# A change to a kernel

A Trainium2 kernel in raw Bass. Each change is traced through the code before it is run; then its result is given, and at the end why.

## The inputs

From the reference program:

~~~python
kernel_name = 'mk_adj_ffn_d1_adj_r2_bff4db'
_drawn_inputs = setup_inputs
def setup_inputs(seed: int=0):
    np.random.seed(seed)
    _w = jnp.asarray
    def _rec_inputs():
        import jax
        import jax.numpy as jnp
        _gk = jax.random.key(seed)
        x = -0.0002928 + 1 * jax.random.normal(jax.random.fold_in(_gk, 1), (64, 128, 128), jnp.float32)
        _w = (1.0 + jnp.arange(128, dtype=jnp.float32)) ** (-0.5)
        _w = _w / _w.mean()
        _pij = jnp.clip(0.03125 * _w[:, None] * _w[None, :], 0.0, 1.0)
        _a = jax.random.uniform(jax.random.fold_in(_gk, 2), (64, 128, 128)) < _pij
        adj = _a.astype(jnp.int32)
        return (x, adj)
    x, adj = _rec_inputs()
    def _L0_gnn_setup():
        import jax, jax.numpy as jnp
        import numpy as np
        ALPHA = 0.2
        NEG_BIG = -9000000000000000.0
        key = jax.random.key(seed)
        k1, k2, k3, k4 = jax.random.split(key, 4)
        B, N, Fin, Fout = (8, 1024, 128, 128)
        h = jax.random.normal(k1, (B, N, Fin), dtype=jnp.float32)
        adj = jax.random.randint(k2, (B, N, N), 0, 2, dtype=jnp.int32)
        gain = 1.414
        limW = gain * np.sqrt(6.0 / (Fin + Fout))
        W = jax.random.uniform(k3, (Fin, Fout), dtype=jnp.float32, minval=-limW, maxval=limW)
        lima = gain * np.sqrt(6.0 / (2 * Fout + 1))
        a = jax.random.uniform(k4, (2 * Fout, 1), dtype=jnp.float32, minval=-lima, maxval=lima)
        return {'h': h, 'adj': adj, 'W': W, 'a': a}
    _L0_gnn_all = _L0_gnn_setup()
    _L0_gnn_in = {k: v for k, v in _L0_gnn_all.items() if k in ('W', 'a')}
    del _L0_gnn_all
    def _L0_ffn_setup():
        import jax, jax.numpy as jnp
        import numpy as np
        D_MODEL = 128
        N_EXPERTS = 16
        HIDDEN = 256
        SCALE = 0.02
        key = jax.random.key(seed)
        ks = jax.random.split(key, 5)
        x = jax.random.normal(ks[0], (4, 4096, D_MODEL), dtype=jnp.float32)
        gate_w = jax.random.normal(ks[1], (D_MODEL, N_EXPERTS), dtype=jnp.float32) * SCALE
        gate_b = jnp.zeros((N_EXPERTS,), dtype=jnp.float32)
        w1 = jax.random.normal(ks[2], (N_EXPERTS, D_MODEL, HIDDEN), dtype=jnp.float32) * SCALE
        w2 = jax.random.normal(ks[3], (N_EXPERTS, D_MODEL, HIDDEN), dtype=jnp.float32) * SCALE
        w3 = jax.random.normal(ks[4], (N_EXPERTS, HIDDEN, D_MODEL), dtype=jnp.float32) * SCALE
        return {'x': x, 'gate_w': gate_w, 'gate_b': gate_b, 'w1': w1, 'w2': w2, 'w3': w3}
    _L0_ffn_all = _L0_ffn_setup()
    _L0_ffn_in = {k: v for k, v in _L0_ffn_all.items() if k in ('gate_w', 'gate_b', 'w1', 'w2', 'w3')}
    del _L0_ffn_all
    return {'x': x, 'adj': adj, 'L0_gnn_W': _L0_gnn_in['W'], 'L0_gnn_a': _L0_gnn_in['a'], 'L0_ffn_gate_w': _L0_ffn_in['gate_w'], 'L0_ffn_gate_b': _L0_ffn_in['gate_b'], 'L0_ffn_w1': _L0_ffn_in['w1'], 'L0_ffn_w2': _L0_ffn_in['w2'], 'L0_ffn_w3': _L0_ffn_in['w3']}
def setup_inputs(seed=0):
    import zlib
    import numpy as np
    out = dict(_drawn_inputs(seed))
    spreads = {'L0_ffn_gate_b': (0.0, 0.8)}
    factors = {'L0_ffn_gate_w': 8.0, 'L0_ffn_w1': 8.0, 'L0_ffn_w2': 8.0, 'L0_ffn_w3': 8.0}
    for name, (base, spread) in spreads.items():
        noise = np.random.default_rng([zlib.crc32(name.encode()), seed]).standard_normal(out[name].shape)
        drawn = base * np.exp(spread * noise) if base else spread * noise
        out[name] = jnp.asarray(drawn.astype(out[name].dtype))
    for name, factor in factors.items():
        out[name] = (out[name] * factor).astype(out[name].dtype)
    return out
~~~

## The kernel

This version passes the check below. Parts that the changes do not touch are left out, as marked.

~~~python
from contextlib import ExitStack
import concourse.bass as bass
from concourse import mybir
F32 = mybir.dt.float32
F32R = mybir.dt.float32r
F16 = mybir.dt.float16
BF16 = mybir.dt.bfloat16
I32 = mybir.dt.int32
U32 = mybir.dt.uint32
ALU = mybir.AluOpType
ACT = mybir.ActivationFunctionType
AX_X = mybir.AxisListType.X
P = 128
EPS = 1e-5
ALPHA = 0.2
NEG_BIG = -9000000000000000.0
def gnn_moe_kernel(nc, x, adj, gnn_w, gnn_a, gate_w, gate_b, w1, w2, w3, out):
    B, N, D = x.shape
    E, _, H = w1.shape
    assert N == P and D == P and H == 2 * P and E == 16
    Q = 4
    GROUPS = B // Q
    A = 4
    TOKENS = B * N
    K = 2
    REGION = TOKENS + P
    assert REGION % P == 0
    NOWHERE = K * TOKENS
    ROW = D + 4
    U = 16
    TILES = -(-(K * TOKENS // P + E - 1) // U) * U
    COUNT_BASE = REGION // P
    rows_dram = nc.dram_tensor("dispatched_rows", [E * REGION + P, ROW], F32).ap()
    result_dram = nc.dram_tensor("expert_results", [K * TOKENS, D], F32).ap()
    ctx = ExitStack()
    with ctx:
        def sb(name, shape, dt):
            return ctx.enter_context(nc.sbuf_tensor(name, shape, dt))
        def sem(name):
            return ctx.enter_context(nc.semaphore(name))
        bank = [ctx.enter_context(nc.psum_tensor(f"bank{i}", [P, 512], F32)) for i in range(8)]
        hT_ps, z_ps, wh_ps, pT_ps, o_ps, h2T_ps, logit_ps, rank_ps = bank
        xT_ps, mlp_ps, gT_ps, y_ps = bank[0:2], bank[2:4], bank[4:6], bank[6:8]
        x_all = sb("x_all", [P, B * D], F32)
        W = 4 * H
        w12_split = sb("w12_split", [P, E * W], F32R)
        w3s = sb("w3s", [P, E * 2 * D], F32)
        ident = sb("ident", [P, P], F32)
        ident_b = sb("ident_b", [P, P], BF16)
        before = sb("before", [P, P], F16)
        ones_h = sb("ones_h", [P, P], F16)
        ones_row = sb("ones_row", [1, P], F32)
        expert_no = sb("expert_no", [P, E], F32)
        dest_all = sb("dest_all", [P, K, B], I32)
# ... lines 55 to 74 left out
        rstd = sb("rstd", [P, 2 * Q], F32)
        shift = sb("shift", [P, 2 * Q], F32)
# ... lines 77 to 88 left out
        pre = sb("pre", [P, Q * D], F32)
        pay = sb("pay", [P, 2, K, Q, ROW], F32)
        h2T = sb("h2T", [P, Q * N], F32)
        logits = sb("logits", [P, Q, E], F32)
        top = sb("top", [P, Q, 8], F32)
        top_i = sb("top_i", [P, Q, 8], U32)
        gap = sb("gap", [P, B], F32)
        chosen = sb("chosen", [P, K, Q, E], F32)
        chosen_h = sb("chosen_h", [P, Q, E], F16)
        group_n = sb("group_n", [P, E], F32)
        count = sb("count", [P, E], F16)
        rank_of = sb("rank_of", [P, K, Q, E], F32)
        pos_f = sb("pos_f", [P, K, Q], F32)
        pos = sb("pos", [P, 2, K, Q], I32)
        gate = sb("gate", [P, K, B], F32)
        exp_gap = sb("exp_gap", [P, B], F32)
# ... lines 105 to 127 left out
        S = 4
# ... lines 129 to 131 left out
        gnn_in = sem("gnn_in")
        gate_in = sem("gate_in")
        adj_in = [sem(f"adj_in{i}") for i in range(A)]
        w12_in = sem("w12_in")
        w3_in = sem("w3_in")
        scattered = [[sem(f"scattered{i}_{k}") for k in range(K)] for i in range(2)]
        filled = sem("filled")
# ... lines 139 to 149 left out
        w12_hi_done = sem("w12_hi_done")
        w12_lo_done = sem("w12_lo_done")
# ... lines 152 to 154 left out
        h_done = sem("h_done")
        hT_done = sem("hT_done")
# ... lines 157 to 173 left out
        logit_done = sem("logit_done")
        chosen_done = sem("chosen_done")
        rank_done = sem("rank_done")
        count_done = sem("count_done")
        pos_done = sem("pos_done")
        ln_done = sem("ln_done")
        rs1_done = sem("rs1_done")
        rs2_done = sem("rs2_done")
        r_done = sem("r_done")
        rstd_done = sem("rstd_done")
        x_stats_done = sem("x_stats_done")
        x2_stats_done = sem("x2_stats_done")
        inv_done = sem("inv_done")
        pre_done = sem("pre_done")
        logit_copied = sem("logit_copied")
        top_done = sem("top_done")
        top_i_done = sem("top_i_done")
        gap_done = sem("gap_done")
        each_chosen = sem("each_chosen")
        group_n_done = sem("group_n_done")
        rank_of_done = sem("rank_of_done")
        pos_f_done = sem("pos_f_done")
        total_done = sem("total_done")
        end_done = sem("end_done")
        tab_step = sem("tab_step")
# ... lines 199 to 216 left out
        def wait(eng, s, value):
            if not isinstance(value, int) or value > 0:
                eng.wait_ge(s, value)
        def wait_apart(eng, *counts):
            if all(isinstance(n, int) for _, n in counts):
                for s, n in counts:
                    wait(eng, s, n)
                return
            counts = [(s, n if isinstance(n, int) else eng.to_reg(n)) for s, n in counts]
            eng.wait_ge(pool_const, 2)
            for s, n in counts:
                wait(eng, s, n)
        def valid(n, end):
            return not isinstance(n, int) or 0 <= n < end
        def iterations(eng, body):
            for it in range(-2, GROUPS + 3):
                body(it, it % 2)
        def tiles(eng, body):
            body(-1, U - 2)
            body(-1, U - 1)
            for j in range(U):
                body(0, j)
            with eng.Fori(1, TILES // U - 1) as trip:
                for j in range(U):
                    body(trip, j)
            for j in range(U):
                body(TILES // U - 1, j)
            for j in range(2):
                body(TILES // U, j)
        def tile_at(trip, j, ahead):
            trip, j = trip + (j + ahead) // U, (j + ahead) % U
            return trip * U + j, trip, j
        def slot_sent(g, slot):
            return 8 * Q * (g - slot)
        def cols(t, g, n=Q * D):
            return t[:, bass.ds(g * n, n)]
        def fill_up(eng, first, end):
            ends = [eng.alloc_register(f"end{e}") for e in range(first, end)]
            eng.wait_ge(end_done, 1)
            eng.reg_load(ends, end_i[0:1, first:end])
            for reg in ends:
                row = eng.snap(reg, donate=True, min_val=0, max_val=E * REGION - P)
                eng.dma_start(rows_dram[bass.ds(row, P), :], zero_rows[:, :]).then_inc(filled, 16)
        block = ctx.enter_context(nc.Block())
        @block.sync
        def _(sp):
            x_v = x.rearrange("b n f -> n b f")
            adj_v = adj.rearrange("b n m -> n b m")
            def load_x(g):
                sp.dma_start(x_all[:, g * Q * D:(g + 1) * Q * D].rearrange("p (q f) -> p q f", q=Q),
                             x_v[:, g * Q:(g + 1) * Q, :]).then_inc(x_in[g % A], 16)
            def load_adj(g):
                wait(sp, mask_done, g - A + 1)
                sp.dma_start(adj_s[:, g % A, :].rearrange("p (q m) -> p q m", q=Q),
                             adj_v[:, g * Q:(g + 1) * Q, :]).then_inc(adj_in[g % A], 16)
            def load_weights(e):
                for k, w in enumerate((w1, w2)):
                    sp.dma_start(w12_split[:, e * W + (2 + k) * H:e * W + (3 + k) * H].bitcast(F32),
                                 w[e, :, :]).then_inc(w12_in, 16)
                sp.dma_start(w3s[:, e * (2 * D):(e + 1) * (2 * D)].rearrange("p (c d) -> p c d", c=2),
                             w3[e, :, :].rearrange("(c p) d -> p c d", c=2)).then_inc(w3_in, 16)
            load_x(0)
            sp.dma_start(gw[:, :], gnn_w).then_inc(gnn_in, 16)
            sp.dma_start(a_col[:, :], gnn_a.rearrange("(k f) o -> f (k o)", k=2),
                         allow_slow_non_contiguous=True).then_inc(gnn_in, 16)
            load_adj(0)
            load_x(1)
# ... lines 284 to 302 left out
            def first_row(trip, j):
                return sp.value_load(table_r[j:j + 1, bass.ds(trip, 1)], min_val=0, max_val=E * REGION)
            def load_rows(first, trip, j):
                wait(sp, y_out[j], trip * 16)
                sp.dma_start(rows[:, j, :], rows_dram[bass.ds(first, P), :]).then_inc(rows_in[j], 16)
            AHEAD = 3
# ... lines 309 to 321 left out
            def load_res(g, s):
                wait(sp, sum_done, g - S + 1)
                for k in range(K):
                    sp.dma_start(res[:, s, k, :].rearrange("p (q d) -> p q d", q=Q),
                                 res_v[:, k, bass.ds(g * Q, Q), :]).then_inc(res_in[s][k], 16)
            for s in range(S):
                load_res(s, s)
# ... lines 329 to 333 left out
        def _(pool):
            nc.gpsimd.memset(ident[:, :], 0.0)
            nc.gpsimd.memset(ones_h[:, :], 1.0)
            nc.gpsimd.memset(before[:, :], 1.0).then_inc(pool_const, 1)
            pool.wait_ge(pool_const, 1)
            nc.gpsimd.affine_select(out=ident[:, :], in_=ident[:, :], compare_op=ALU.not_equal, fill=1.0,
                                    base=0, pattern=[[-1, P]], channel_multiplier=1)
            nc.gpsimd.affine_select(out=before[:, :], in_=before[:, :], compare_op=ALU.is_gt, fill=0.0,
                                    base=0, pattern=[[1, P]], channel_multiplier=-1)
            nc.gpsimd.iota(expert_no[:, :], [[1, E]], base=0, channel_multiplier=0,
                           allow_small_or_imprecise_dtypes=True)
            nc.gpsimd.iota(tile_no[:, :], [[1, U]], base=0, channel_multiplier=U,
                           allow_small_or_imprecise_dtypes=True)
            nc.gpsimd.iota(dest_all[:, :, :], [[TOKENS, K], [N, B]], base=0, channel_multiplier=1)
            nc.gpsimd.iota(count[:, :], [[COUNT_BASE, E]], base=0, channel_multiplier=0,
                           allow_small_or_imprecise_dtypes=True).then_inc(pool_const, 1)
            def scatter(g, slot):
                wait_apart(pool, (pos_done, g + 1),
                           (pay1_done, g + 1))
                for k in range(K):
                    for q in range(Q):
                        nc.gpsimd.indirect_dma_start(
                            out=rows_dram, out_offset=bass.IndirectOffsetOnAxis(
                                ap=pos[:, slot, k, q:q + 1].bitcast(U32), axis=0),
                            in_=pay[:, slot, k, q, :], in_offset=None,
                        ).then_inc(scattered[slot][k], 16)
            with pool.Fori(0, GROUPS // 2) as pair:
                scatter(pair * 2, 0)
                scatter(pair * 2 + 1, 1)
            def send_y(trip, j):
                wait_apart(pool, (y_copied, trip * U + (j + 1)))
                nc.gpsimd.indirect_dma_start(
                    out=result_dram, out_offset=bass.IndirectOffsetOnAxis(
                        ap=rows[:, j, D:D + 1].bitcast(U32), axis=0),
                    in_=y[:, j, :], in_offset=None, bounds_check=NOWHERE - 1, oob_is_err=False,
                ).then_inc(y_out[j], 16)
            with pool.Fori(0, TILES // U) as trip:
                for j in range(U):
                    send_y(trip, j)
            with pool.Fori(0, GROUPS // S) as trip:
                for s in range(S):
                    g = trip * S + s
                    pool.wait_ge(gated[0], g + 1)
                    nc.gpsimd.tensor_tensor(cols(x_all, g), cols(x_all, g), res[:, s, 0, :], ALU.add)\
                        .then_inc(first_added, 1)
        @block.tensor
        def _(pe):
            pe.wait_ge(pool_const, 2)
            pe.wait_ge(gnn_in, 32)
            nc.tensor.transpose(hT_ps[:, 0:P], gw[:, :], ident[:, :]).then_inc(gwT_done, 1)
            pe.wait_ge(gwT_copied, 1)
            pe.wait_ge(a_spread, 1)
            for k in range(2):
                last = nc.tensor.matmul(z_ps[:, k * P:(k + 1) * P], gwT[:, :], a_rep[:, k, :], start=True, stop=True)
            last.then_inc(wa_done, 1)
            pe.wait_ge(wa_copied, 1)
            def body(it, s):
                g = it
                if valid(g, GROUPS):
                    pe.wait_ge(h_done, g + 1)
                    wait(pe, hT_copied, g)
                    for q in range(Q):
                        last = nc.tensor.transpose(hT_ps[:, q * N:(q + 1) * N], h[:, q * D:(q + 1) * D], ident[:, :])
                    last.then_inc(hT_done, 1)
                g = it - 2
                if valid(g, GROUPS):
# ... lines 400 to 427 left out
                if valid(g, GROUPS):
# ... lines 429 to 432 left out
                    nc.tensor.matmul(z_ps[:, :], ident_b[:, :], mask[:, s, :], start=False, stop=True,
                                     skip_group_check=True).then_inc(z_done, 1)
                g = it - 3
                if valid(g, GROUPS):
                    if isinstance(g, int) and g == 0:
                        pe.wait_ge(gate_in, 16 * (1 + Q))
                    pe.wait_ge(h2T_copied, g + 1)
                    wait(pe, logit_copied, g)
                    nc.tensor.matmul(logit_ps[:, 0:Q * E], ones_row[:, :], bias_row[:, :, :], start=True, stop=False,
                                     skip_group_check=True)
                    for q in range(Q):
# ... lines 444 to 452 left out
                    last.then_inc(wh_done, 1)
                g = it - 3
                if valid(g, GROUPS):
                    pe.wait_ge(chosen_done, g + 1)
                    wait(pe, count_done, g)
                    wait(pe, rank_of_done, g)
                    nc.tensor.matmul(rank_ps[:, 0:Q * E], before[:, :], chosen_h[:, :, :], start=True, stop=False,
                                     skip_group_check=True)
                    nc.tensor.matmul(rank_ps[:, 0:Q * E], ones_h[:, :], count[:, :].unsqueeze(1).to_broadcast([P, Q, E]),
                                     start=False, stop=False, skip_group_check=True)
                    for r in range(1, Q):
                        last = nc.tensor.matmul(rank_ps[:, r * E:Q * E], ones_h[:, :], chosen_h[:, 0:Q - r, :],
                                                start=False, stop=(r == Q - 1), skip_group_check=True)
                    last.then_inc(rank_done, 1)
            iterations(pe, body)
            pe.wait_ge(count_done, GROUPS)
            pe.wait_ge(pos_done, GROUPS)
            nc.tensor.matmul(rank_ps[:, 0:E], ones_h[:, :], count[:, :], start=True, stop=True).then_inc(total_done, 1)
            pe.wait_ge(tab_done, 1)
            for k in range(2):
                last = nc.tensor.transpose(logit_ps[0:U, k * P:(k + 1) * P], tab3[:, k, :], ident[:, :])
            last.then_inc(tabT_done, 1)
            pe.wait_ge(table_done, 1)
            pe.wait_ge(w12_lo_done, E)
            pe.wait_ge(w3_in, 16 * E)
            expert_reg = [pe.alloc_register(f"expert{j}") for j in range(U)]
            expert = {}
            def load_expert(trip, j):
                pe.reg_load(expert_reg[j], table_e[j:j + 1, bass.ds(trip, 1)])
            def read_expert(j):
                expert[j] = pe.snap(expert_reg[j], min_val=0, max_val=E - 1)
            load_expert(0, 0)
            def tile(trip, j):
                n, tr, m = tile_at(trip, j, 2)
                if valid(n, TILES):
                    pe.wait_ge(rows_in[m], tr * 16 + 16)
                    nc.tensor.transpose(xT_ps[m % 2][:, 0:P], rows[:, m, 0:D], ident[:, :]).then_inc(xT_done, 1)
                n, tr, m = tile_at(trip, j, -2)
                if valid(n, TILES):
                    if j < 3:
                        read_expert(m)
                    w = w3s[:, bass.ds(expert[m] * (2 * D), 2 * D)]
                    pe.wait_ge(hidT_copied, n + 1)
                    wait(pe, y_copied, n - 1)
                    for c in range(2):
                        last = nc.tensor.matmul(y_ps[m % 2][:, 0:D], hidT[:, m % 2, c * P:(c + 1) * P],
                                                w[:, c * D:(c + 1) * D], start=(c == 0), stop=(c == 1))
                    last.then_inc(y_done, 1)
                n, tr, m = tile_at(trip, j, -1)
                if valid(n, TILES):
                    pe.wait_ge(hid_done, n + 1)
                    for c in range(2):
                        last = nc.tensor.transpose(gT_ps[m % 2][:, c * P:(c + 1) * P],
                                                   hid[:, m % 2, c * P:(c + 1) * P], ident[:, :])
                    last.then_inc(hidT_done, 1)
                n, tr, m = tile_at(trip, j, 1)
                if valid(n, TILES):
                    read_expert(m)
                    w = w12_split[:, bass.ds(expert[m] * W, W)]
                    pe.wait_ge(xT_lo_done, n + 1)
                    for k, (rows_part, w_part) in enumerate(((xT_hi, 0), (xT_lo, 0), (xT_hi, 2 * H))):
                        last = nc.tensor.matmul(mlp_ps[m % 2][:, :], rows_part[:, m % 2, :], w[:, w_part:w_part + 2 * H],
                                                start=(k == 0), stop=(k == 2))
                    last.then_inc(mlp_done, 1)
                n, tr, m = tile_at(trip, j, 2)
                if valid(n, TILES) and not (isinstance(n, int) and n == 0):
                    load_expert(tr, m)
            tiles(pe, tile)
        @block.scalar
        def _(act):
# ... lines 523 to 527 left out
            def body(it, s):
                g = it
                if valid(g, GROUPS):
                    act.wait_ge(hT_done, g + 1)
                    wait(act, wh_done, g)
                    nc.scalar.activation(hT[:, :], hT_ps[:, :], ACT.Copy).then_inc(hT_copied, 1)
                g = it - 1
                if valid(g, GROUPS):
                    act.wait_ge(e_done, g + 1)
                    wait(act, pT_done, g)
                    for q in range(Q):
                        last = nc.scalar.activation(prob[:, q * N:(q + 1) * N], neg_e[:, q * N:(q + 1) * N], ACT.Exp,
                                                    bias=neg_max[:, 1 - s, q:q + 1], scale=-1.0,
                                                    accum_out=row_sum[:, 1 - s, q:q + 1])
                    last.then_inc(prob_done, 1)
                g = it - 2
                if valid(g, GROUPS):
                    act.wait_ge(v_done, g + 1)
                    wait(act, x2_done, g)
                    nc.scalar.activation(exp_v[:, :], v1m[:, :], ACT.Exp, bias=ones_e[:, 0:1]).then_inc(exp_done, 1)
                g = it - 3
                if valid(g, GROUPS):
                    act.wait_ge(h2T_done, g + 1)
                    wait(act, logit_done, g)
                    nc.scalar.activation(h2T[:, :], h2T_ps[:, :], ACT.Copy).then_inc(h2T_copied, 1)
                g = it - 1
                if valid(g, GROUPS):
                    act.wait_ge(pT_done, g + 1)
                    wait(act, o_done, g)
                    nc.scalar.activation(probT[:, :], pT_ps[:, :], ACT.Copy).then_inc(pT_copied, 1)
                g = it
                if valid(g, GROUPS):
                    act.wait_ge(z_done, g + 1)
                    wait(act, e_done, g)
                    nc.scalar.activation(relu_z[:, :], z_ps[:, :], ACT.Relu, scale=1 / ALPHA - 1).then_inc(relu_done, 1)
                if valid(it + 2, GROUPS) or valid(it - 2, GROUPS):
                    act.wait_ge(stats_done, it + 3)
                    nc.scalar.activation(lnv[:, :], mv[:, :, 1], ACT.Ln, bias=eps_col[:, 0:1]).then_inc(ln_done, 1)
                    act.wait_ge(ln_done, it + 3)
                    nc.scalar.activation(rs0[:, :], lnv[:, :], ACT.Exp, scale=-0.5).then_inc(rs_done, 1)
                g = it
                if valid(g, GROUPS):
                    act.wait_ge(wh_done, g + 1)
                    wait(act, o_done, g - 1)
                    nc.scalar.activation(wh[:, s, :], wh_ps[:, :], ACT.Copy, bias=-1.0).then_inc(wh_copied, 1)
                g = it - 2
                if valid(g, GROUPS):
                    counts = [(rstd_done, g + 5)]
                    if not isinstance(g, int) or g >= 2:
                        counts += [(scattered[s][0], slot_sent(g, s))]
                    wait_apart(act, *counts)
                    for q in range(Q):
                        last = nc.scalar.activation(pay[:, s, 0, q, 0:D], x_all[:, bass.ds(g * (Q * D) + q * D, D)],
                                                    ACT.Identity, bias=shift[:, q:q + 1], scale=rstd[:, q:q + 1])
                    last.then_inc(pay0_done, 1)
            iterations(act, body)
            act.wait_ge(w12_in, 32 * E)
            for e in range(E):
                nc.scalar.activation(w12_split[:, e * W:e * W + 2 * H],
                                     w12_split[:, e * W + 2 * H:(e + 1) * W].bitcast(F32), ACT.Copy).then_inc(w12_hi_done, 1)
            act.wait_ge(gap_done, GROUPS)
            nc.scalar.activation(exp_gap[:, :], gap[:, :], ACT.Exp).then_inc(gap_exp, 1)
            fill_up(act, E // 2, E)
            nc.scalar.preload_act_table_set("silu_and_others")
            def tile(trip, j):
                n, tr, m = tile_at(trip, j, 0)
                if valid(n, TILES):
                    act.wait_ge(mlp_done, n + 1)
                    wait(act, hid_done, n - 1)
                    nc.scalar.activation(silu[:, m % 2, :], mlp_ps[m % 2][:, 0:H], ACT.Silu).then_inc(silu_done, 1)
                n, tr, m = tile_at(trip, j, 2)
                if valid(n, TILES):
                    act.wait_ge(xT_done, n + 1)
                    wait(act, mlp_done, n - 1)
                    nc.scalar.activation(xT_hi[:, m % 2, :], xT_ps[m % 2][:, 0:P], ACT.Copy).then_inc(xT_hi_done, 1)
                n, tr, m = tile_at(trip, j, -2)
                if valid(n, TILES):
                    act.wait_ge(y_done, n + 1)
                    wait(act, y_out[m], tr * 16)
                    nc.scalar.activation(y[:, m, :], y_ps[m % 2][:, 0:D], ACT.Copy).then_inc(y_copied, 1)
# ... lines 608 to 614 left out
        def _(dve):
# ... lines 616 to 629 left out
            def body(it, s):
# ... lines 631 to 644 left out
                if valid(m, GROUPS):
                    dve.wait_ge(adj_in[m % A], m // A * 16 + 16)
                    wait(dve, z_done, m - 1)
                    nc.vector.tensor_scalar(mask[:, 1 - s, :], adj_s[:, m % A, :], 0, NEG_BIG, ALU.is_le, ALU.mult)\
                        .then_inc(mask_done, 1)
                    dve.wait_ge(rstd_done, m + 1)
                    wait(dve, hT_done, m)
                    for q in range(Q):
                        last = nc.vector.tensor_scalar(h[:, q * D:(q + 1) * D],
                                                       x_all[:, m * (Q * D) + q * D:m * (Q * D) + (q + 1) * D],
                                                       rstd[:, Q + q:Q + q + 1], shift[:, Q + q:Q + q + 1],
                                                       ALU.mult, ALU.add)
                    last.then_inc(h_done, 1)
                if valid(g, GROUPS):
                    dve.wait_ge(v_done, g + 1)
                    nc.vector.scalar_tensor_tensor(pre[:, :], v1m[:, :], -1.0, xg, ALU.max, ALU.add).then_inc(pre_done, 1)
                g = it - 3
                if valid(g, GROUPS):
# ... lines 663 to 700 left out
                g = it - 3
                if valid(g, GROUPS):
                    dve.wait_ge(logit_done, g + 1)
                    nc.vector.tensor_copy(logits[:, :, :], logit_ps[:, 0:Q * E]).then_inc(logit_copied, 1)
                    wait_apart(dve, (logit_copied, g + 1))
                    for q in range(Q):
                        last = nc.vector.max(top[:, q, :], logits[:, q, :])
                    last.then_inc(top_done, 1)
                    wait_apart(dve, (top_done, g + 1))
                    for q in range(Q):
                        last = nc.vector.max_index(top_i[:, q, :], top[:, q, :], logits[:, q, :])
                    last.then_inc(top_i_done, 1)
                if newton:
                    dve.wait_ge(rs_done, it + 3)
                    nc.vector.scalar_tensor_tensor(rs1[:, :], mv[:, :, 1], EPS, rs0[:, :], ALU.add, ALU.mult)\
                        .then_inc(rs1_done, 1)
                if valid(g, GROUPS):
                    dve.wait_ge(top_i_done, g + 1)
                    nc.vector.tensor_tensor(
                        chosen[:, :, :, :],
# ... lines 721 to 730 left out
                if newton:
                    dve.wait_ge(rs2_done, it + 3)
                    wait(dve, pay0_done, it - 2)
                    if valid(it + 1, GROUPS):
                        wait(dve, h_done, it + 2)
                    nc.vector.scalar_tensor_tensor(rstd[:, :], rs2[:, :], 1.5, rs0[:, :], ALU.add, ALU.mult)\
                        .then_inc(r_done, 1)
                if valid(g, GROUPS):
                    dve.wait_ge(each_chosen, g + 1)
                    wait(dve, rank_done, g)
                    nc.vector.tensor_tensor(chosen_h[:, :, :], chosen[:, 0, :, :], chosen[:, 1, :, :], ALU.add)\
                        .then_inc(chosen_done, 1)
                if newton:
                    dve.wait_ge(r_done, it + 3)
                    nc.vector.scalar_tensor_tensor(shift[:, :], mv[:, :, 0], -1.0, rstd[:, :], ALU.mult, ALU.mult)\
                        .then_inc(rstd_done, 1)
                if valid(g, GROUPS):
                    dve.wait_ge(chosen_done, g + 1)
                    nc.vector.tensor_reduce(group_n[:, :], chosen_h[:, :, :].rearrange("p q e -> p e q"),
                                            AX_X, ALU.add).then_inc(group_n_done, 1)
                g = it
                if valid(g, GROUPS):
                    wait_apart(dve, (relu_done, g + 1),
# ... lines 754 to 756 left out
                            neg_e[:, q * N:(q + 1) * N], z_ps[:, q * N:(q + 1) * N], relu_z[:, q * N:(q + 1) * N],
                            -ALPHA, 3.0e38, ALU.add, ALU.min, neg_max[:, s, q:q + 1])
                    last.then_inc(e_done, 1)
                g = it - 3
                if valid(g, GROUPS):
                    dve.wait_ge(rank_done, g + 1)
                    nc.vector.tensor_tensor(
                        rank_of[:, :, :, :],
                        rank_ps[:, 0:Q * E].rearrange("p (q e) -> p q e", q=Q).unsqueeze(1).to_broadcast([P, K, Q, E]),
                        chosen[:, :, :, :], ALU.mult).then_inc(rank_of_done, 1)
                    dve.wait_ge(group_n_done, g + 1)
                    nc.vector.tensor_tensor(count[:, :], count[:, :], group_n[:, :], ALU.add).then_inc(count_done, 1)
                    dve.wait_ge(rank_of_done, g + 1)
                    nc.vector.tensor_reduce(pos_f[:, :, :], rank_of[:, :, :, :], AX_X, ALU.add).then_inc(pos_f_done, 1)
                    dve.wait_ge(pos_f_done, g + 1)
                    nc.vector.tensor_copy(pos[:, 1 - s, :, :], pos_f[:, :, :]).then_inc(pos_done, 1)
            iterations(dve, body)
            dve.wait_ge(total_done, 1)
            nc.vector.tensor_copy(end_i[:, :], rank_ps[:, 0:E]).then_inc(end_done, 1)
            nc.vector.scalar_tensor_tensor(cnt_i[:, :], rank_ps[:, 0:E], float(P - 1), region_no[:, :],
                                           ALU.add, ALU.subtract).then_inc(tab_step, 1)
            dve.wait_ge(tab_step, 1)
            nc.vector.tensor_scalar(ntile_i[:, :], cnt_i[:, :], 7, None, ALU.arith_shift_right).then_inc(tab_step, 1)
# ... lines 780 to 802 left out
            nc.vector.tensor_copy(table_e[:, :], logit_ps[0:U, 0:P])
            nc.vector.tensor_copy(table_r[:, :], logit_ps[0:U, P:2 * P]).then_inc(table_done, 1)
            dve.wait_ge(gap_exp, 1)
            nc.vector.tensor_scalar(gden[:, :], exp_gap[:, :], 1.0, None, ALU.add).then_inc(gate_step, 1)
            dve.wait_ge(gate_step, 1)
            nc.vector.reciprocal(gate[:, 0, :], gden[:, :]).then_inc(gate_step, 1)
            dve.wait_ge(gate_step, 2)
            nc.vector.tensor_tensor(gate[:, 1, :], exp_gap[:, :], gate[:, 0, :], ALU.mult).then_inc(gate_step, 1)
            for e in range(E):
                dve.wait_ge(w12_hi_done, e + 1)
                lo = w12_split[:, e * W + 2 * H:(e + 1) * W]
                nc.vector.tensor_tensor(lo, lo.bitcast(F32), w12_split[:, e * W:e * W + 2 * H].bitcast(F32),
                                        ALU.subtract).then_inc(w12_lo_done, 1)
            def tile(trip, j):
                n, tr, m = tile_at(trip, j, 0)
                if valid(n, TILES):
                    dve.wait_ge(silu_done, n + 1)
                    wait(dve, hidT_done, n - 1)
                    nc.vector.tensor_tensor(hid[:, m % 2, :], silu[:, m % 2, :], mlp_ps[m % 2][:, H:2 * H], ALU.mult)\
                        .then_inc(hid_done, 1)
                n, tr, m = tile_at(trip, j, -1)
                if valid(n, TILES):
                    dve.wait_ge(hidT_done, n + 1)
                    wait(dve, y_done, n - 1)
                    nc.vector.tensor_copy(hidT[:, m % 2, :], gT_ps[m % 2][:, 0:H]).then_inc(hidT_copied, 1)
                n, tr, m = tile_at(trip, j, 2)
                if valid(n, TILES):
                    dve.wait_ge(xT_hi_done, n + 1)
                    nc.vector.tensor_tensor(xT_lo[:, m % 2, :], xT_ps[m % 2][:, 0:P], xT_hi[:, m % 2, :].bitcast(F32),
                                            ALU.subtract).then_inc(xT_lo_done, 1)
            tiles(dve, tile)
            dve.wait_ge(gate_step, 3)
            def gate_result(trip, s, k):
                dve.wait_ge(res_in[s][k], trip * 16 + 16)
                r = res[:, s, k, :].rearrange("p (q d) -> p q d", q=Q)
                nc.vector.tensor_tensor(r, r, gate[:, k, bass.ds((trip * S + s) * Q, Q)].unsqueeze(2).to_broadcast([P, Q, D]),
                                        ALU.mult).then_inc(gated[k], 1)
            def add_second(g, s):
                dve.wait_ge(first_added, g + 1)
                dve.wait_ge(gated[1], g + 1)
                nc.vector.tensor_tensor(cols(x_all, g), cols(x_all, g), res[:, s, 1, :], ALU.add).then_inc(sum_done, 1)
# ... lines 844 to 854 left out
_INS = ["x", "adj", "L0_gnn_W", "L0_gnn_a", "L0_ffn_gate_w", "L0_ffn_gate_b", "L0_ffn_w1", "L0_ffn_w2", "L0_ffn_w3"]
def kernel(**inputs):
# ... lines 857 to 861 left out
    for name in _INS:
        a = np.ascontiguousarray(inputs[name])
        arrays[f"in_{name}"] = a
        args.append(nc.dram_tensor(f"in_{name}", a.shape, mybir.dt.from_np(a.dtype), kind="ExternalInput").ap())
    x = arrays["in_x"]
    args.append(nc.dram_tensor("out", x.shape, mybir.dt.from_np(x.dtype), kind="ExternalOutput").ap())
# ... lines 868 to 871 left out
~~~

## The check

Each version is built for the chip and then run in the instruction-level simulator with its race detector on. The run must end, and the outputs must be finite and agree with the reference within bounds. A version can fail by a data race, a semaphore race, a deadlock, NaN or inf, wrong values, a read of memory that it has not written, or a refusal by the build. The simulator fills memory that was never written with NaN and refuses most reads of bytes that still belong to an earlier tile.

## Change 1, to the kernel above

~~~diff
--- before.py
+++ after.py
@@ -21,6 +21,7 @@
     Q = 4
     GROUPS = B // Q
     A = 4
+    H_EARLY = 3
     TOKENS = B * N
     K = 2
     REGION = TOKENS + P
@@ -48,6 +49,7 @@
         ident = sb("ident", [P, P], F32)
         ident_b = sb("ident_b", [P, P], BF16)
         before = sb("before", [P, P], F16)
+        after = sb("after", [P, P], F16)
         ones_h = sb("ones_h", [P, P], F16)
         ones_row = sb("ones_row", [1, P], F32)
         expert_no = sb("expert_no", [P, E], F32)
@@ -89,16 +91,13 @@
         pre = sb("pre", [P, Q * D], F32)
         pay = sb("pay", [P, 2, K, Q, ROW], F32)
         h2T = sb("h2T", [P, Q * N], F32)
-        logits = sb("logits", [P, Q, E], F32)
         top = sb("top", [P, Q, 8], F32)
         top_i = sb("top_i", [P, Q, 8], U32)
         gap = sb("gap", [P, B], F32)
         chosen = sb("chosen", [P, K, Q, E], F32)
-        chosen_h = sb("chosen_h", [P, Q, E], F16)
-        group_n = sb("group_n", [P, E], F32)
+        chosen_h = sb("chosen_h", [P, 2, Q, E], F16)
         count = sb("count", [P, E], F16)
         rank_of = sb("rank_of", [P, K, Q, E], F32)
-        pos_f = sb("pos_f", [P, K, Q], F32)
         pos = sb("pos", [P, 2, K, Q], I32)
         gate = sb("gate", [P, K, B], F32)
         exp_gap = sb("exp_gap", [P, B], F32)
@@ -174,7 +173,6 @@
         logit_done = sem("logit_done")
         chosen_done = sem("chosen_done")
         rank_done = sem("rank_done")
-        count_done = sem("count_done")
         pos_done = sem("pos_done")
         ln_done = sem("ln_done")
         rs1_done = sem("rs1_done")
@@ -185,14 +183,11 @@
         x2_stats_done = sem("x2_stats_done")
         inv_done = sem("inv_done")
         pre_done = sem("pre_done")
-        logit_copied = sem("logit_copied")
         top_done = sem("top_done")
         top_i_done = sem("top_i_done")
         gap_done = sem("gap_done")
         each_chosen = sem("each_chosen")
-        group_n_done = sem("group_n_done")
         rank_of_done = sem("rank_of_done")
-        pos_f_done = sem("pos_f_done")
         total_done = sem("total_done")
         end_done = sem("end_done")
         tab_step = sem("tab_step")
@@ -334,12 +329,15 @@
         def _(pool):
             nc.gpsimd.memset(ident[:, :], 0.0)
             nc.gpsimd.memset(ones_h[:, :], 1.0)
+            nc.gpsimd.memset(after[:, :], 1.0)
             nc.gpsimd.memset(before[:, :], 1.0).then_inc(pool_const, 1)
             pool.wait_ge(pool_const, 1)
             nc.gpsimd.affine_select(out=ident[:, :], in_=ident[:, :], compare_op=ALU.not_equal, fill=1.0,
                                     base=0, pattern=[[-1, P]], channel_multiplier=1)
             nc.gpsimd.affine_select(out=before[:, :], in_=before[:, :], compare_op=ALU.is_gt, fill=0.0,
                                     base=0, pattern=[[1, P]], channel_multiplier=-1)
+            nc.gpsimd.affine_select(out=after[:, :], in_=after[:, :], compare_op=ALU.is_ge, fill=0.0,
+                                    base=0, pattern=[[-1, P]], channel_multiplier=1)
             nc.gpsimd.iota(expert_no[:, :], [[1, E]], base=0, channel_multiplier=0,
                            allow_small_or_imprecise_dtypes=True)
             nc.gpsimd.iota(tile_no[:, :], [[1, U]], base=0, channel_multiplier=U,
@@ -387,6 +385,14 @@
                 last = nc.tensor.matmul(z_ps[:, k * P:(k + 1) * P], gwT[:, :], a_rep[:, k, :], start=True, stop=True)
             last.then_inc(wa_done, 1)
             pe.wait_ge(wa_copied, 1)
+            def rest_of_group(g):
+                pe.wait_ge(rank_of_done, g + 1)
+                last = nc.tensor.matmul(rank_ps[:, 0:Q * E], after[:, :], chosen_h[:, g % 2, :, :], start=False, stop=False,
+                                        skip_group_check=True)
+                for r in range(1, Q):
+                    last = nc.tensor.matmul(rank_ps[:, 0:(Q - r) * E], ones_h[:, :], chosen_h[:, g % 2, r:Q, :],
+                                            start=False, stop=(r == Q - 1), skip_group_check=True)
+                return last
             def body(it, s):
                 g = it
                 if valid(g, GROUPS):
@@ -437,7 +443,7 @@
                     if isinstance(g, int) and g == 0:
                         pe.wait_ge(gate_in, 16 * (1 + Q))
                     pe.wait_ge(h2T_copied, g + 1)
-                    wait(pe, logit_copied, g)
+                    wait(pe, top_i_done, g)
                     nc.tensor.matmul(logit_ps[:, 0:Q * E], ones_row[:, :], bias_row[:, :, :], start=True, stop=False,
                                      skip_group_check=True)
                     for q in range(Q):
@@ -453,21 +459,21 @@
                     last.then_inc(wh_done, 1)
                 g = it - 3
                 if valid(g, GROUPS):
+                    if g == 0:
+                        nc.tensor.matmul(rank_ps[:, 0:Q * E], ones_h[:, :],
+                                         count[:, :].unsqueeze(1).to_broadcast([P, Q, E]),
+                                         start=True, stop=False, skip_group_check=True)
+                    else:
+                        rest_of_group(g - 1)
                     pe.wait_ge(chosen_done, g + 1)
-                    wait(pe, count_done, g)
-                    wait(pe, rank_of_done, g)
-                    nc.tensor.matmul(rank_ps[:, 0:Q * E], before[:, :], chosen_h[:, :, :], start=True, stop=False,
+                    nc.tensor.matmul(rank_ps[:, 0:Q * E], before[:, :], chosen_h[:, g % 2, :, :], start=False, stop=False,
                                      skip_group_check=True)
-                    nc.tensor.matmul(rank_ps[:, 0:Q * E], ones_h[:, :], count[:, :].unsqueeze(1).to_broadcast([P, Q, E]),
-                                     start=False, stop=False, skip_group_check=True)
                     for r in range(1, Q):
-                        last = nc.tensor.matmul(rank_ps[:, r * E:Q * E], ones_h[:, :], chosen_h[:, 0:Q - r, :],
+                        last = nc.tensor.matmul(rank_ps[:, r * E:Q * E], ones_h[:, :], chosen_h[:, g % 2, 0:Q - r, :],
                                                 start=False, stop=(r == Q - 1), skip_group_check=True)
                     last.then_inc(rank_done, 1)
             iterations(pe, body)
-            pe.wait_ge(count_done, GROUPS)
-            pe.wait_ge(pos_done, GROUPS)
-            nc.tensor.matmul(rank_ps[:, 0:E], ones_h[:, :], count[:, :], start=True, stop=True).then_inc(total_done, 1)
+            rest_of_group(GROUPS - 1).then_inc(total_done, 1)
             pe.wait_ge(tab_done, 1)
             for k in range(2):
                 last = nc.tensor.transpose(logit_ps[0:U, k * P:(k + 1) * P], tab3[:, k, :], ident[:, :])
@@ -550,6 +556,15 @@
                     act.wait_ge(h2T_done, g + 1)
                     wait(act, logit_done, g)
                     nc.scalar.activation(h2T[:, :], h2T_ps[:, :], ACT.Copy).then_inc(h2T_copied, 1)
+                g = it + 1
+                if H_EARLY <= g < GROUPS:
+                    wait_apart(act, (rstd_done, g + 1),
+                               (hT_done, g))
+                    for q in range(Q):
+                        last = nc.scalar.activation(h[:, q * D:(q + 1) * D], x_all[:, bass.ds(g * (Q * D) + q * D, D)],
+                                                    ACT.Identity, bias=shift[:, Q + q:Q + q + 1],
+                                                    scale=rstd[:, Q + q:Q + q + 1])
+                    last.then_inc(h_done, 1)
                 g = it - 1
                 if valid(g, GROUPS):
                     act.wait_ge(pT_done, g + 1)
@@ -565,6 +580,11 @@
                     nc.scalar.activation(lnv[:, :], mv[:, :, 1], ACT.Ln, bias=eps_col[:, 0:1]).then_inc(ln_done, 1)
                     act.wait_ge(ln_done, it + 3)
                     nc.scalar.activation(rs0[:, :], lnv[:, :], ACT.Exp, scale=-0.5).then_inc(rs_done, 1)
+                e = it - 3
+                if valid(e, E):
+                    act.wait_ge(w12_in, 32 * E if e == E - 1 else 32 * (e + 1))
+                    nc.scalar.activation(w12_split[:, e * W:e * W + 2 * H],
+                                         w12_split[:, e * W + 2 * H:(e + 1) * W].bitcast(F32), ACT.Copy).then_inc(w12_hi_done, 1)
                 g = it
                 if valid(g, GROUPS):
                     act.wait_ge(wh_done, g + 1)
@@ -581,10 +601,6 @@
                                                     ACT.Identity, bias=shift[:, q:q + 1], scale=rstd[:, q:q + 1])
                     last.then_inc(pay0_done, 1)
             iterations(act, body)
-            act.wait_ge(w12_in, 32 * E)
-            for e in range(E):
-                nc.scalar.activation(w12_split[:, e * W:e * W + 2 * H],
-                                     w12_split[:, e * W + 2 * H:(e + 1) * W].bitcast(F32), ACT.Copy).then_inc(w12_hi_done, 1)
             act.wait_ge(gap_done, GROUPS)
             nc.scalar.activation(exp_gap[:, :], gap[:, :], ACT.Exp).then_inc(gap_exp, 1)
             fill_up(act, E // 2, E)
@@ -647,14 +663,16 @@
                     wait(dve, z_done, m - 1)
                     nc.vector.tensor_scalar(mask[:, 1 - s, :], adj_s[:, m % A, :], 0, NEG_BIG, ALU.is_le, ALU.mult)\
                         .then_inc(mask_done, 1)
-                    dve.wait_ge(rstd_done, m + 1)
-                    wait(dve, hT_done, m)
-                    for q in range(Q):
+                    if m < H_EARLY:
+                        dve.wait_ge(rstd_done, m + 1)
+                        wait(dve, hT_done, m)
+                    for q in range(Q if m < H_EARLY else 0):
                         last = nc.vector.tensor_scalar(h[:, q * D:(q + 1) * D],
                                                        x_all[:, m * (Q * D) + q * D:m * (Q * D) + (q + 1) * D],
                                                        rstd[:, Q + q:Q + q + 1], shift[:, Q + q:Q + q + 1],
                                                        ALU.mult, ALU.add)
-                    last.then_inc(h_done, 1)
+                    if m < H_EARLY:
+                        last.then_inc(h_done, 1)
                 if valid(g, GROUPS):
                     dve.wait_ge(v_done, g + 1)
                     nc.vector.scalar_tensor_tensor(pre[:, :], v1m[:, :], -1.0, xg, ALU.max, ALU.add).then_inc(pre_done, 1)
@@ -701,14 +719,12 @@
                 g = it - 3
                 if valid(g, GROUPS):
                     dve.wait_ge(logit_done, g + 1)
-                    nc.vector.tensor_copy(logits[:, :, :], logit_ps[:, 0:Q * E]).then_inc(logit_copied, 1)
-                    wait_apart(dve, (logit_copied, g + 1))
-                    for q in range(Q):
-                        last = nc.vector.max(top[:, q, :], logits[:, q, :])
+                    for q in range(Q):
+                        last = nc.vector.max(top[:, q, :], logit_ps[:, q * E:(q + 1) * E])
                     last.then_inc(top_done, 1)
                     wait_apart(dve, (top_done, g + 1))
                     for q in range(Q):
-                        last = nc.vector.max_index(top_i[:, q, :], top[:, q, :], logits[:, q, :])
+                        last = nc.vector.max_index(top_i[:, q, :], top[:, q, :], logit_ps[:, q * E:(q + 1) * E])
                     last.then_inc(top_i_done, 1)
                 if newton:
                     dve.wait_ge(rs_done, it + 3)
@@ -738,16 +754,12 @@
                 if valid(g, GROUPS):
                     dve.wait_ge(each_chosen, g + 1)
                     wait(dve, rank_done, g)
-                    nc.vector.tensor_tensor(chosen_h[:, :, :], chosen[:, 0, :, :], chosen[:, 1, :, :], ALU.add)\
+                    nc.vector.tensor_tensor(chosen_h[:, g % 2, :, :], chosen[:, 0, :, :], chosen[:, 1, :, :], ALU.add)\
                         .then_inc(chosen_done, 1)
                 if newton:
                     dve.wait_ge(r_done, it + 3)
                     nc.vector.scalar_tensor_tensor(shift[:, :], mv[:, :, 0], -1.0, rstd[:, :], ALU.mult, ALU.mult)\
                         .then_inc(rstd_done, 1)
-                if valid(g, GROUPS):
-                    dve.wait_ge(chosen_done, g + 1)
-                    nc.vector.tensor_reduce(group_n[:, :], chosen_h[:, :, :].rearrange("p q e -> p e q"),
-                                            AX_X, ALU.add).then_inc(group_n_done, 1)
                 g = it
                 if valid(g, GROUPS):
                     wait_apart(dve, (relu_done, g + 1),
@@ -757,6 +769,12 @@
                             neg_e[:, q * N:(q + 1) * N], z_ps[:, q * N:(q + 1) * N], relu_z[:, q * N:(q + 1) * N],
                             -ALPHA, 3.0e38, ALU.add, ALU.min, neg_max[:, s, q:q + 1])
                     last.then_inc(e_done, 1)
+                e = it - 3
+                if valid(e, E):
+                    dve.wait_ge(w12_hi_done, e + 1)
+                    lo = w12_split[:, e * W + 2 * H:(e + 1) * W]
+                    nc.vector.tensor_tensor(lo, lo.bitcast(F32), w12_split[:, e * W:e * W + 2 * H].bitcast(F32),
+                                            ALU.subtract).then_inc(w12_lo_done, 1)
                 g = it - 3
                 if valid(g, GROUPS):
                     dve.wait_ge(rank_done, g + 1)
@@ -764,12 +782,8 @@
                         rank_of[:, :, :, :],
                         rank_ps[:, 0:Q * E].rearrange("p (q e) -> p q e", q=Q).unsqueeze(1).to_broadcast([P, K, Q, E]),
                         chosen[:, :, :, :], ALU.mult).then_inc(rank_of_done, 1)
-                    dve.wait_ge(group_n_done, g + 1)
-                    nc.vector.tensor_tensor(count[:, :], count[:, :], group_n[:, :], ALU.add).then_inc(count_done, 1)
                     dve.wait_ge(rank_of_done, g + 1)
-                    nc.vector.tensor_reduce(pos_f[:, :, :], rank_of[:, :, :, :], AX_X, ALU.add).then_inc(pos_f_done, 1)
-                    dve.wait_ge(pos_f_done, g + 1)
-                    nc.vector.tensor_copy(pos[:, 1 - s, :, :], pos_f[:, :, :]).then_inc(pos_done, 1)
+                    nc.vector.tensor_reduce(pos[:, 1 - s, :, :], rank_of[:, :, :, :], AX_X, ALU.max).then_inc(pos_done, 1)
             iterations(dve, body)
             dve.wait_ge(total_done, 1)
             nc.vector.tensor_copy(end_i[:, :], rank_ps[:, 0:E]).then_inc(end_done, 1)
@@ -808,11 +822,6 @@
             nc.vector.reciprocal(gate[:, 0, :], gden[:, :]).then_inc(gate_step, 1)
             dve.wait_ge(gate_step, 2)
             nc.vector.tensor_tensor(gate[:, 1, :], exp_gap[:, :], gate[:, 0, :], ALU.mult).then_inc(gate_step, 1)
-            for e in range(E):
-                dve.wait_ge(w12_hi_done, e + 1)
-                lo = w12_split[:, e * W + 2 * H:(e + 1) * W]
-                nc.vector.tensor_tensor(lo, lo.bitcast(F32), w12_split[:, e * W:e * W + 2 * H].bitcast(F32),
-                                        ALU.subtract).then_inc(w12_lo_done, 1)
             def tile(trip, j):
                 n, tr, m = tile_at(trip, j, 0)
                 if valid(n, TILES):
~~~

### Trace

1. The hunks in order:
 - Constants: `H_EARLY = 3`.
 - Buffers: adds `after` [P,128] F16. Drops `logits`, `group_n`, `pos_f`. `chosen_h` gains two slots.
 - Semaphores: drops `count_done`, `logit_copied`, `group_n_done`, `pos_f_done`.
 - Pool: builds `after`.
 - PE: `rest_of_group`; the logit wait becomes `top_i_done`; `rank_ps` (bank 7) accumulates across all groups; `total_done` moves.
 - ACT: `h` for groups 3 and up; the `w12_split` high parts move into the iterations, with a new `w12_in` count.
 - DVE: `h` only for `m < 3`; max and max_index read `logit_ps` (bank 6); `group_n` and the count update go; the low-part subtraction moves into the iterations; `pos` is reduced directly with max.

2. Space per partition: `after` adds 256 bytes and the second `chosen_h` slot 128; `logits` 256, `group_n` 64 and `pos_f` 32 go. Net growth is 32 bytes. The total cannot be formed.

3. `after`: the memset precedes that of `before`, whose increment is waited with `pool.wait_ge(pool_const, 1)`. The select keeps p - j >= 0. `before` keeps j - p > 0, so the two are exact complements. PE waits `pool_const` 2, raised by the later `count` iota. Each Q7 core handles its own partitions in both steps, so no cross-core read arises.

4. Is the running rank right? `count` stays at 65*e (REGION 8320/128), at most 975, exact in F16. The opening matmul with `start=True` writes 8320*e in all four blocks and sets their bits. `before` plus the r matmuls add to block q the earlier tokens of the group. `rest_of_group` adds tokens p >= j of block q, and through `rank_ps[:, 0:(Q - r) * E]` with `chosen_h[..., r:Q, :]` all later blocks. Every block then holds the base plus the whole group total, which is the next group's start. After group 15, `rank_ps[:, 0:E]` is base plus totals, as `end_i` expects. Integers to 133120 are exact in fp32. The values hold.

5. Does accumulation collide with a reader of bank 7? `rest_of_group(g)` has `pe.wait_ge(rank_of_done, g + 1)`, and the rank_of multiply is the only iteration reader. For g=0 that multiply raises 1, and PE at group 1 waits 1. The final one waits 16. The removed `pos_done` wait guarded no bank 7 access. This is ordered.

6. `chosen_h` slots: DVE writes slot 0 for g=2 after `wait(dve, rank_done, g)`, value 2. That increment belongs to group 1's last matmul, issued after `rest_of_group(0)`; the Trainium skill's TensorE page says MATMULs complete in program order. Slot 0's readers are finished. The same holds at g=15.

7. `pos`: exactly one of 16 entries per row of `rank_of` can be nonzero and none is negative, so max equals the old sum. Shapes are [P,K,Q] on both sides, and max is not a low-precision sum. Slot `1 - s` is g % 2 for g = it - 3. Is `rank_of` overwritten while the previous reduce reads it? The next multiply waits `rank_done` g+1, which follows PE's `chosen_done` g+1, raised by a DVE instruction queued after that reduce on a strict FIFO. That orders it.

8. Logits from PSUM: VectorE may read PSUM, `max` has one tensor input, and the max_index pair has only `logit_ps` in PSUM. PE's next write waits `top_i_done` g, raised by the last max_index, so bank 6 is not written under either read. Lines 721 to 730 are left out; any use of `logits` there cannot be checked.

9. `h` on ACT: first g=3 at it=2, waiting `rstd_done` 4 (DVE at it=1) and `hT_done` 3, so PE has read `h` of group 2. Could the two incrementing engines confuse `h_done`? ACT's first increment follows `hT_done` 3, itself behind DVE's third, so counts are ordered. DVE's overwrite of `rstd` at it=2 carries `wait(dve, h_done, it + 2)`, value 4, which now protects ACT's reads; `shift` follows. At it=14 the value is 16, from g=15. ACT issues `h` before the Ln/Exp that DVE needs, so no cycle forms here. `Identity` with pointer scale and bias is also the form of `pay0`.

10. Weights: e = it - 3 for it 3 to 18 covers 0 to 15. DVE waits `w12_hi_done` e+1 before subtracting, and PE later waits `w12_lo_done` 16, so the high and low parts are ordered against each other.

11. Is the new load wait sound? The old line was `act.wait_ge(w12_in, 32 * E)`, the grand total of 512, reachable only when all 32 DMAs had landed. The new one is `32 * E if e == E - 1 else 32 * (e + 1)`: 32 for e=0, 256 for e=7, 512 for e=15. The two arms of that expression coincide at e=15, so only the last trip waits for everything. `load_weights` gives every expert's two DMAs `.then_inc(w12_in, 16)` on this one semaphore.

12. Run e=0 with experts 0 and 1 in flight. The DMA page of the Trainium skill says each participating engine posts its own +1 and that two in-flight DMAs sharing a semaphore can satisfy a partial count early. For example, `w1[0]` at 16, `w2[0]` at 12 and `w1[1]` at 4 make 32, while part of `w2[0]` is still unwritten. Unless another wait has held ACT back, it would then read `w12_split[:, 2*H:4*H]` during the write.

13. Does something serialise the loads? `load_weights` contains no wait. Its call sites are in lines 284 to 302, left out, so a wait on `w12_in` there cannot be excluded. Printed pacing comes from `load_adj`, which waits `mask_done` g - 3; that limits issue to a few groups ahead of DVE, not to one outstanding weight pair. Nothing printed makes SP wait for ACT's high part of e or for `w12_in` before e+1. Elsewhere in-flight loads get separate semaphores (`adj_in[g % A]`, `res_in[s][k]`), or a shared one is waited at its total (`gnn_in` 32). The new partial wait departs from both.

14. Could it instead hang? If the weights were queued behind late `load_adj` calls, ACT at it=3 would block DVE and hence `mask_done`. That order is in the same omitted lines, so it remains only a possibility.

15. Ranking: the rank, chosen, logits and `h` rewrites hold. The partial wait on `w12_in` can be met by a later expert's increments, whatever the values come out to be. The forecast is a semaphore race on it, with a data race on `w12_split` as its consequence; unseen serialisation would be the route to a pass.

Verdict before the run: it fails with a semaphore race (chance of passing: 23 in 100).

### Result

The version failed with a semaphore race.

~~~text
SemaphoreRace: Activation (I-4691) waits for semaphore $110 w12_in >= 384, which can be met by SP (I-136) (incremented it to 368), SP (I-137) (incremented it to 384) and also by SP (I-148) (incremented it to 496), SP (I-149) (incremented it to 512): on hardware the wait may pass after either.
~~~

## Trying a fix

Steps 11 to 13 found this fault: with `e` 11, ACT's `w12_in` wait of 32 * 12 = 384 counts up to I-136 and I-137 (368, 384), yet I-148 and I-149 (496, 512) can supply its increments. Each expert needs a semaphore whose total is waited for.

~~~diff
--- before.py
+++ after.py
@@ -132,5 +132,5 @@
         gate_in = sem("gate_in")
         adj_in = [sem(f"adj_in{i}") for i in range(A)]
-        w12_in = sem("w12_in")
+        w12_in = [sem(f"w12_in{e}") for e in range(E)]
         w3_in = sem("w3_in")
         scattered = [[sem(f"scattered{i}_{k}") for k in range(K)] for i in range(2)]
@@ -268,5 +268,5 @@
                 for k, w in enumerate((w1, w2)):
                     sp.dma_start(w12_split[:, e * W + (2 + k) * H:e * W + (3 + k) * H].bitcast(F32),
-                                 w[e, :, :]).then_inc(w12_in, 16)
+                                 w[e, :, :]).then_inc(w12_in[e], 16)
                 sp.dma_start(w3s[:, e * (2 * D):(e + 1) * (2 * D)].rearrange("p (c d) -> p c d", c=2),
                              w3[e, :, :].rearrange("(c p) d -> p c d", c=2)).then_inc(w3_in, 16)
@@ -583,5 +583,5 @@
                 e = it - 3
                 if valid(e, E):
-                    act.wait_ge(w12_in, 32 * E if e == E - 1 else 32 * (e + 1))
+                    act.wait_ge(w12_in[e], 32)
                     nc.scalar.activation(w12_split[:, e * W:e * W + 2 * H],
                                          w12_split[:, e * W + 2 * H:(e + 1) * W].bitcast(F32), ACT.Copy).then_inc(w12_hi_done, 1)
~~~

Each semaphore now receives only the two increments of 16 for its expert, and the wait for 32 counts both, so no other load can meet it. The issue order stays, and each wait needs only its own expert's loads, so no new cycle arises. The patch adds 15 semaphores; the total under the limit rests on left-out lines, as does any unseen use of `w12_in`. A second fault may have been hidden, notably in the moved `h` or ranking work. Chance of passing: 83 in 100.

The patched version passed the check.

The run confirms that one semaphore per expert, each waited at its total of 32, cures the fault; the patched version was not run on a chip. The patch keeps the high-part work inside the iterations and adds no wait, but uses 15 more semaphores. Separate semaphores are not the only repair, though the try says that each expert needs one: issuing the later loads only after ACT's wait, or after the counted loads have completed, would also have removed the race. The second fault that the forecast allowed for did not show. `w3_in`, the other semaphore of `load_weights`, needs no repair, because its printed wait is for the total, `16 * E`.

## Why change 1 failed

The rule comes from the message and from the Trainium skill's DMA page: each participating DMA engine posts its own +1, and two in-flight DMAs sharing a semaphore can meet a partial count before the earlier has landed. The kernel before the change waited for the grand total, `32 * E`, which the count reaches only when all 32 loads have landed.

A chip could be harmed too: the page reports stale reads seen on trn2 in one test program with two in-flight DMAs on one semaphore. This kernel itself was not run on one.

The trace in hindsight. Steps 11 to 13 decided it. One aside is false. Step 5 says that the removed `pos_done` wait guarded no bank 7 access, but `pe.wait_ge(pos_done, GROUPS)` came after group 15's `rank_of` read of `rank_ps` and before the old final matmul into it, so it did order that pair. The step's conclusion stands, because `rest_of_group(GROUPS - 1)` waits `rank_of_done` 16 instead.

Step 12 worked the case at e = 0, while the message names the wait of e = 11. Step 13 left those lines open, and the message settles that no sufficient serialisation is there. Step 14's hang did not occur: the patched version keeps the same issue order and ends. The open doubt in step 8 about left-out uses of `logits` closes too.

To carry over. When a wait on a semaphore shared by several DMAs is for a partial count, check whether the increments that it does not count are ordered after the wait or after the increments that it counts. If they are ordered after neither, and nothing else has shown the waiting engine that the counted loads have landed, add such an order, wait for the grand total, or give each group that is waited for its own semaphore, waited at its full total.
